# A change to a kernel

A Trainium2 kernel in raw Bass for eight cores. Each change is traced through the code before it is run; then its result is given, and at the end why.

## The inputs

The reference program's inputs, by name, type and shape, before any split over the cores:

~~~text
L0_attn_hidden_states: float32 [1, 8192, 2048]
L0_attn_Wq: float32 [2048, 2048]
L0_attn_Wk: float32 [2048, 2048]
L0_attn_Wv: float32 [2048, 2048]
L0_attn_Wo: float32 [2048, 2048]
L0_attn_bo: float32 [2048]
L0_ffn_w1: float32 [5632, 2048]
L0_ffn_w2: float32 [5632, 2048]
L0_ffn_w3: float32 [2048, 5632]
~~~

## The kernel

This version passes the check below. Parts that the changes do not touch are left out, as marked.

~~~python
import numpy as np
import ml_dtypes
from collections import namedtuple
import concourse.bass as bass
import concourse.mybir as mybir
from concourse.bass_utils import run_bass_kernel_spmd
F32 = mybir.dt.float32
BF16 = mybir.dt.bfloat16
I16 = mybir.dt.int16
AF = mybir.ActivationFunctionType
ALU = mybir.AluOpType
AX = mybir.AxisListType
BF16NP = ml_dtypes.bfloat16
NCORES = 8
T = 1024
S = 8192
D = 2048
FF = 5632
NFC = 44
NDC = 16
NPAIR = 15
NABS = 50
NBLK = 14
CSH = 20.0
NEG = -1.0e9
EPS_LN = 1.0e-5
EPS_Q = 1.0e-8
SWAP = [i ^ 16 for i in range(32)]
Step = namedtuple("Step", "n p qc kt o masked run i last")
Group = namedtuple("Group", "kind p part index")
def plan():
    steps, runs, base = [], [], []
    def add_run(p, qc, kts):
        r = len(runs)
        for i, kt in enumerate(kts):
            d = kt - (qc * 4 if p == 15 else 4 + qc * 4)
            diag = 0 <= d < 4 and not (p == 15 and kt >= 8)
            steps.append(Step(len(steps), p, qc, kt, d * 128 if diag else 0, diag,
                              r, i, i == len(kts) - 1))
        runs.append((p, qc, len(steps) // 2 - 1))
# ... lines 41 to 68 left out
    before, rest = groups[:nbefore], groups[nbefore:]
    points = [(0.0, 0.0), (4.0, 3.2)] + [(base[p] + 2.2, 10.0 * p + 6.0) for p in range(1, 14)]
    points.append((base[14] + 6.0, float(len(rest))))
    def made(b):
        for (b0, g0), (b1, g1) in zip(points, points[1:]):
            if b <= b1:
                return g0 + (g1 - g0) * (b - b0) / (b1 - b0)
        return float(len(rest))
# ... lines 77 to 83 left out
    def turn(kind, x, *blocks):
        for h, b in enumerate(blocks):
            turns.setdefault(b, []).append((kind, x, h))
# ... lines 87 to 89 left out
    for p in range(NPAIR):
        at = []
# ... lines 92 to 99 left out
                turn("g", x, *b)
        elif p < 13:
            t = 4 * p + 4
            if p == 1:
                at += [(3, "stat", t), (4, "stat", t + 1), (9, "stat", t + 2),
                       (11, "stat", t + 3), (12, "norm", t), (14, "norm", t + 1),
                       (17, "norm", t + 2), (19, "norm", t + 3)]
                b = base[1] + 15
            else:
                at += [(4, "stat", t + 2), (6, "stat", t + 3), (7, "stat", t),
                       (8, "stat", t + 1), (11, "norm", t), (13, "norm", t + 1),
                       (14, "norm", t + 2), (16, "norm", t + 3)]
                b = base[p] + 12
            for k in range(4):
                turn("g", t + k, b + 2 * k, b + 2 * k + 1)
        sums = {0: (), 1: ((6, 4), (10, 4), (13, 4)), 6: (), 7: (),
                9: ((1, 4), (3, 4), (5, 4), (10, 4)),
                13: [(i, k % 2) for k, i in enumerate((4, 5, 6, 7, 8, 10, 11, 12))],
                14: [(i, k % 2) for k, i in enumerate((1, 3, 5, 7))]}
        for p1 in (10, 11, 12):
            sums[p1] = ((14, 0), (17, 1))
        for i, k in sums.get(p, ((1, 4), (3, 4), (5, 4), (10, 4), (12, 4))):
            at.append((i, "abs", na))
            room[na] = k
            na += 1
        at.sort(key=lambda u: u[0])
        for i, kind, x in at:
            back.setdefault(base[p] + i, []).append((kind, x))
    assert na == NABS
    return steps, runs, base, before, rest, share, done, back, room, turns
STEPS, RUNS, BASE, BEFORE, REST, SHARE, DONE, BACK, ROOM, TURN = plan()
NBLOCK = len(STEPS) // 2
NITER = NBLOCK + 5
PLACE = {}
NEXT = {}
# ... lines 135 to 140 left out
AFAR = [u for n in range(BASE[8], NITER) for u in BACK.get(n, []) if u[0] == "abs"][0]
GROUPS = BEFORE + REST
DONEAT = {g[:3]: b for b, gs in DONE.items() for g in gs}
ABSAT = {x: b for b, us in BACK.items() for kind, x in us if kind == "abs"}
TURNAT = {u: (b, i) for b, us in TURN.items() for i, u in enumerate(us)}
FIND = {g[:3]: g for g in GROUPS}
MIDDLE = [min(lo + 8, hi) for lo, hi in SHARE]
for (kind, x, h), (b, i) in TURNAT.items():
    assert i < 2 and (kind == "l" or x < 4 or b > DONEAT["vg", x // 4 - 1, 0])
LASTG = {qc: r for r, (p, qc, e) in enumerate(RUNS) if p == 15}
FIRSTG = {qc: r for r, (p, qc, e) in reversed(list(enumerate(RUNS))) if p == 15}
def late():
    at = {}
# ... lines 154 to 165 left out
LATE = late()
WORDER = [x for b in sorted(LATE) for kind, x in LATE[b] if kind == "wo"]
PORDER = [x for x in WORDER if x != 14] + [14]
class Engine:
    def __init__(self):
        self.last = None
class Count:
    def __init__(self, sem, name, table, engine=None):
        self.sem, self.name, self.table, self.engine = sem, name, table, engine
        self.n = 0
    def up(self, step=None, by=1):
        self.n += by
        if step is not None:
            self.table[self.name, step] = self.n
        if self.engine is not None:
            self.engine.last = (self.sem, self.n)
        return self.sem, by
    def at(self, step):
        if "complete" in self.table:
            return self.sem, self.table[self.name, step]
        return self.sem, 1
def build_nc(table):
    nc = bass.Bass(target_bir_lowering=False, dynamic_dma_scratch_size=4096)
    d_xhal = nc.dram_tensor("x_hal", [1536, D], F32, kind="ExternalInput")
    d_xg = nc.dram_tensor("x_glob", [S, D], F32, kind="ExternalInput")
    d_wq = nc.dram_tensor("wq_t", [16, 128, D], F32, kind="ExternalInput")
    d_wk = nc.dram_tensor("wk_t", [16, 128, D], F32, kind="ExternalInput")
    d_wv = nc.dram_tensor("wv_t", [16, 128, D], F32, kind="ExternalInput")
    d_wo = nc.dram_tensor("wo_t", [16, 128, D], F32, kind="ExternalInput")
    d_bo = nc.dram_tensor("bo_bc", [128, D], F32, kind="ExternalInput")
    d_w1 = nc.dram_tensor("w1_t", [NFC, 128, D], F32, kind="ExternalInput")
    d_w2 = nc.dram_tensor("w2_t", [NFC, 128, D], F32, kind="ExternalInput")
    d_w3 = nc.dram_tensor("w3_t", [NFC, 128, D], F32, kind="ExternalInput")
    d_cl = nc.dram_tensor("cos_loc", [128, 1536], BF16, kind="ExternalInput")
    d_sl = nc.dram_tensor("sin_loc", [128, 1536], BF16, kind="ExternalInput")
    d_cg = nc.dram_tensor("cos_glob", [128, S], BF16, kind="ExternalInput")
    d_sg = nc.dram_tensor("sin_glob", [128, S], BF16, kind="ExternalInput")
    d_msk = nc.dram_tensor("triangle", [128, 256], BF16, kind="ExternalInput")
    d_bl = nc.dram_tensor("bias_loc", [128, 24], F32, kind="ExternalInput")
    d_bg = nc.dram_tensor("bias_glob", [128, 128], F32, kind="ExternalInput")
    d_id = nc.dram_tensor("identb", [128, 128], BF16, kind="ExternalInput")
    d_y = nc.dram_tensor("y", [T, D], F32, kind="ExternalOutput")
    d_r1 = nc.dram_tensor("r1", [T, D], F32, kind="Internal")
    from contextlib import ExitStack
    es = ExitStack()
    with es:
        E = es.enter_context
        AB = E(nc.sbuf_tensor("AB", [128, 45056], BF16))
        XA = E(nc.sbuf_tensor("XA", [128, 24576], BF16))
        MID = E(nc.sbuf_tensor("MID", [128, 16384], BF16))
        WQS = E(nc.sbuf_tensor("WQS", [128, 8192], BF16))
        XS = E(nc.sbuf_tensor("XS", [128, 2048], F32))
        AUX = E(nc.sbuf_tensor("AUX", [128, 7168], BF16))
        XL2 = E(nc.sbuf_tensor("XL2", [128, 2048], BF16))
        EXT = E(nc.sbuf_tensor("EXT", [128, 3072], BF16))
        BIA = E(nc.sbuf_tensor("BIA", [128, 152], F32))
        IDE = E(nc.sbuf_tensor("IDE", [128, 128], BF16))
        TRI = E(nc.sbuf_tensor("TRI", [128, 256], BF16))
        ONB = E(nc.sbuf_tensor("ONB", [128, 64], BF16))
        STT = E(nc.sbuf_tensor("STT", [128, 24], F32))
        SM = E(nc.sbuf_tensor("SM", [128, 32], F32))
        BNL = E(nc.sbuf_tensor("BNL", [128, 48], F32))
        AS = E(nc.sbuf_tensor("AS", [128, 88], F32))
        AB32 = AB.bitcast(F32)
        XA32 = XA.bitcast(F32)
        MID32 = MID.bitcast(F32)
# ... lines 232 to 236 left out
        KG = lambda kt: AB[:, 16384 + kt * 128:16384 + (kt + 1) * 128]
        KGB = lambda kt: AB[:, 16384 + kt * 128:16384 + kt * 128 + 512]
        VG = lambda kt: AB[:, 24576 + kt * 128:24576 + (kt + 1) * 128]
        GAO = lambda qc: AB32[:, 16384 + qc * 1024:16384 + qc * 1024 + 512]
        GAD = lambda qc: AB32[:, 16384 + qc * 1024 + 512:16384 + qc * 1024 + 1024]
# ... lines 242 to 245 left out
        QL = lambda p, c0, c1: MID[:, p % 2 * 1024 + c0:p % 2 * 1024 + c1]
        QGL = lambda c0, c1: EXT[:, c0:c1]
        KL = lambda p, c0, c1: MID[:, 2048 + p % 2 * 1536 + c0:2048 + p % 2 * 1536 + c1]
        VL = lambda p, kt: MID[:, 7168 + p % 2 * 1536 + kt * 128:7296 + p % 2 * 1536 + kt * 128]
        EX = lambda n: MID[:, 10240 + n % 4 * 1024:11264 + n % 4 * 1024]
        EX3 = lambda n: EX(n).rearrange("p (h q) -> p h q", h=2)
        XLT3 = lambda x: XLT[x % 2].rearrange("p (h c) -> p h c", h=2)
        XLT = [MID[:, 14336:16384], XL2[:]]
        WQ, WK, WV = WQS[:, 0:2048], WQS[:, 2048:4096], WQS[:, 4096:6144]
        WKG, WVG = WQS[:, 6144:8192], AB[:, 14336:16384]
        WQG = AB[:, 4096:6144]
        CG, SG = EXT[:, 1024:1536], EXT[:, 1536:2048]
        T1, T2 = MID[:, 6144:6656], MID[:, 6656:7168]
        REC = EXT32[:, 1024:1536]
        CL = lambda c0, c1: AUX[:, 4096 + c0:4096 + c1]
        SL = lambda c0, c1: AUX[:, 5632 + c0:5632 + c1]
        RUNBUF = [(AB32[:, 15360:15872], AB32[:, 15872:16384]),
                  (AB32[:, 10240:10752], AB32[:, 14336:14848]),
                  (MID32[:, 1792:2304], MID32[:, 4352:4864])]
        def runbuf(r):
            slot = [p for p in range(NPAIR) if BASE[p] <= RUNS[r][2]][-1]
            return RUNBUF[0 if slot < 10 else 1 if slot < 14 else 2]
        AVS = lambda r: runbuf(r)[0]
        SWP = lambda r: runbuf(r)[1]
        TRI3 = TRI[:].rearrange("p (h q) -> p h q", h=2)
        halves = lambda x: x.rearrange("p (h c) -> p h c", h=2)
        pairs2, pairs3 = AB32[:, 3072:5120], AB32[:, 5120:7168]
        keys = halves(AB32[:, 8192:16384])
        pstage = [halves(XS[:, 0:2048]), halves(AUX32[:, 0:2048]), halves(pairs2),
                  halves(pairs3)]
        def stage(u):
            k = PLACE[u]
            if u[0] == "stat":
                p = u[1] // 4 - 1
            else:
                p = [p for p in range(NPAIR) if ABSAT[u[1]] >= BASE[p]][-1]
            if k == 4:
                return halves(AB32[:, 10240:12288]) if p < 6 else keys[:, :, 1024:2048]
            if k == 2 and p >= 6:
                return keys[:, :, 0:1024]
            if k == 3 and p >= 10:
                return keys[:, :, 1024:2048]
            return pstage[k]
# ... lines 289 to 292 left out
        RG = lambda m: STT[:, 2 + m:3 + m]
        ASR = lambda m: STT[:, 5 + m:6 + m]
        GL = lambda m: STT[:, 8 + m:9 + m]
        SH = lambda tc: STT[:, 16 + tc:17 + tc]
        SX = lambda x, i: SM[:, x % 4 * 8 + i:x % 4 * 8 + i + 1]
        S4 = lambda pp, i: SM[:, pp * 16 + i:pp * 16 + i + 1]
        ONE = EXT32[:, 1024:1152]
        def wo_t(i):
            if i < 4:
                return AB[:, 36864 + i * 2048:36864 + (i + 1) * 2048]
            if i < 8:
                return XA[:, (i - 4) * 2048:(i - 3) * 2048]
            return AB[:, 16384 + (i - 8) * 2048:16384 + (i - 7) * 2048]
        BOBC = AUX32[:, 0:2048]
        APJ = lambda par: XA32[:, 4096 + par * 2048:6144 + par * 2048]
        X4 = lambda par: XA32[:, 8192 + par * 2048:10240 + par * 2048]
        XN = AB[:, 32768:34816]
# ... lines 310 to 313 left out
        WST = lambda k: XS[:, 0:2048] if k == 0 else XA32[:, (k - 1) * 2048:k * 2048]
        AW = lambda k: XA32[:, 6144 + k * 2048:8192 + k * 2048]
        QI = lambda k: (AUX[:, 4096:6144] if k == 0 else AUX[:, 0:2048]).bitcast(I16)
# ... lines 317 to 321 left out
        TMPO = AUX32[:, 3072:3584]
        BST = XA32[:, 11264:11456]
        def acc3(tc, c):
            if c < 2:
                return MID32[:, tc * 1024 + c * 512:tc * 1024 + (c + 1) * 512]
            return WQS32[:, tc * 512:(tc + 1) * 512]
        pSA = E(nc.psum_tensor("pSA", [128, 1024], F32))
        pSB = E(nc.psum_tensor("pSB", [128, 1024], F32))
        pAV = E(nc.psum_tensor("pAV", [128, 512], F32))
        pDN = E(nc.psum_tensor("pDN", [128, 512], F32))
        pG = E(nc.psum_tensor("pG", [128, 512], F32))
        pT = E(nc.psum_tensor("pT", [128, 1024], BF16))
# ... lines 334 to 341 left out
        def sem(name):
            return E(nc.semaphore(name))
        ET, EV, EA = Engine(), Engine(), Engine()
# ... lines 345 to 347 left out
        dcount = lambda name: Count(sem(name), name, table)
# ... lines 349 to 352 left out
        v_nrm, v_gam, v_tr, v_wo = (vcount("v_nrm"), vcount("v_gam"), vcount("v_tr"),
                                    vcount("v_wo"))
        v_r1, v_xn, v_q, v_hid = vcount("v_r1"), vcount("v_xn"), vcount("v_q"), vcount("v_hid")
        v_acc, v_out = vcount("v_acc"), vcount("v_out")
        a_ln, a_exp, a_val, a_den = (acount("a_ln"), acount("a_exp"), acount("a_val"),
                                     acount("a_den"))
        a_gam, a_wo, a_sig, a_out = (acount("a_gam"), acount("a_wo"), acount("a_sig"),
                                     acount("a_out"))
        a_tr = acount("a_tr")
        p_msk = dcount("p_msk")
        l_c, l_cl = dcount("l_c"), dcount("l_cl")
        l_p = [dcount("l_p%d" % k) for k in range(4)]
        l_s = [dcount("l_s%d" % k) for k in range(5)]
        l_wqkv = [dcount("l_wq"), dcount("l_wk"), dcount("l_wv")]
        l_wg = [dcount("l_wgq"), dcount("l_wgk"), dcount("l_wgv")]
        l_swp = dcount("l_swp")
        l_cg, l_bo, l_id = dcount("l_cg"), dcount("l_bo"), dcount("l_id")
        l_wo = [dcount("l_wo%d" % k) for k in range(8)]
        l_x4 = [dcount("l_x40"), dcount("l_x41")]
        l_w12 = [dcount("l_w12%d" % k) for k in range(4)]
        l_aw = [dcount("l_aw%d" % k) for k in range(3)]
        l_w3 = [dcount("l_w30"), dcount("l_w31")]
        l_r1 = [dcount("l_r10"), dcount("l_r11")]
        s_r1 = [dcount("s_r10"), dcount("s_r11")]
        s_o = [dcount("s_o0"), dcount("s_o1")]
        block = E(nc.Block())
        def kt0(g):
            return (g.p + 2) * 4
        def normed(tt):
            return (a_ln if tt < 8 and tt % 2 else v_ln).at(("xlt", "l", tt))
        def left(r):
            return v_nrm.at(r if RUNS[r][0] == 15 else ("left", r))
        def chains(b):
            return [(r, p, qc) for r, p, qc in ended(b) if p < 15 or r == LASTG[qc]]
        def ended(b):
            return [(r, p, qc) for r, (p, qc, e) in enumerate(RUNS) if e + 2 == b]
        def wbuf(n):
            return 0 if n < 4 else n % 4
        def wprev(n):
            if n in (5, 6, 7):
                return None
            return n - 1 if n < 5 else n - 4
# ... lines 395 to 400 left out
        def up_bank(g):
            return banks[up_at[g] % 8]
        def beside(n):
            if n < 4:
                return []
            if n < NFC:
                k = n - 4
                left = 2 * NFC - NABS
                lo, hi = [min(left, (left * x + 34) // 35) for x in (k, k + 1)]
                return [(1, NABS - NFC + j) for j in range(lo, hi)]
            k = n - NFC
            lo, hi = [min(NFC, (44 * x + 38) // 39) for x in (k, k + 1)]
            return [(2, j) for j in range(lo, hi)]
# ... lines 414 to 431 left out
        def _(t):
# ... lines 433 to 492 left out
            def values(*block):
                for s in block:
                    n, p, kt = s.n, s.p, s.kt
                    if s.i == 0 and s.run:
                        t.wait_ge(*left(s.run - 1))
                        if RUNS[s.run - 1][0] < 15:
                            t.wait_ge(*a_den.at(("left", s.run - 1)))
                    if kt % 4 == 0 or s.i == 0:
                        if p < 15:
                            t.wait_ge(*a_val.at(FIND["v", p, kt // 4]))
                        else:
                            t.wait_ge(*a_val.at(FIND["vg", kt // 4 - 2, 0]))
                    t.wait_ge(*(p_msk.at(n) if s.masked else a_exp.at(n)))
                    w = VG(kt) if p == 15 else VL(p, kt)
                    for h in range(2):
                        t.matmul(pAV[h * 64:h * 64 + 64, s.o:512], w[:, h * 64:h * 64 + 64],
                                 EX(n)[:, h * 512 + s.o:h * 512 + 512],
                                 start=(s.i == 0), stop=s.last, tile_position=(0, h * 64))
                for s in block:
                    for h in range(2):
                        c = h * 64 + s.i % 2 * 32
                        if s.i == 1 and s.o:
                            t.matmul(pDN[c:c + 32, :], ONB[:, 32:64],
                                     EX(s.n - 1)[:, h * 512:h * 512 + 512],
                                     start=True, stop=False, tile_position=(0, c))
                        i = t.matmul(pDN[c:c + 32, s.o:512], ONB[:, 0:32],
                                     EX(s.n)[:, h * 512 + s.o:h * 512 + 512],
                                     start=(s.i == 0 or s.i == 1 and s.o == 0),
                                     stop=block[1].last, tile_position=(0, c))
                i.then_inc(*t_av.up(s.n // 2))
            def turned(b, i):
                u = TURN[b][i]
                x, h = u[1], u[2]
                t.wait_ge(*v_ln.at(("xlt",) + u[:2]))
                t.wait_ge(*a_exp.at(2 * b + i))
                for k in range(8):
                    m = t.transpose(pS16[i][:, k * 128:(k + 1) * 128],
                                    XLT[x % 2][:, (h * 8 + k) * 128:(h * 8 + k + 1) * 128],
                                    IDE[:])
                m.then_inc(*t_tr.up(u))
            def turn_whole(tt):
                t.wait_ge(*normed(tt))
                if tt >= 2:
                    t.wait_ge(*a_tr.at(("l", tt - 2)))
                for k in range(16):
                    i = t.transpose(pS16[tt % 2][:, k * 128:(k + 1) * 128],
                                    XLT[tt % 2][:, k * 128:(k + 1) * 128], IDE[:])
                i.then_inc(*t_tr.up(("l", tt)))
# ... lines 541 to 566 left out
            def transposes2(tc):
                for rnd, dst in ((0, pG16), (1, pT)):
                    t.wait_ge(*v_xn.at(tc))
                    if tc:
                        t.wait_ge(*v_tr.at(("f", tc - 1, rnd)))
                    for k in range(8):
                        i = t.transpose(dst[:, k * 128:(k + 1) * 128],
                                        XN[:, (rnd * 8 + k) * 128:(rnd * 8 + k + 1) * 128],
                                        IDE[:])
                    i.then_inc(*t_tr.up(("f", tc, rnd)))
            def wo_product(g, pc):
                tc, hs = divmod(g, 4)
                return t.matmul(banks[g % 6], attn_fm(pc)[:, tc * 128:(tc + 1) * 128],
                                wo_t(pc)[:, hs * 512:(hs + 1) * 512],
                                start=(pc == PORDER[0]), stop=(pc == PORDER[15]))
            t.wait_ge(*left(len(RUNS) - 1))
            t.wait_ge(*a_den.at(("left", len(RUNS) - 1)))
            for i, pc in enumerate(PORDER):
                if i == 0 or WORDER.index(pc) // 2 != WORDER.index(PORDER[i - 1]) // 2:
                    t.wait_ge(*l_wo[WORDER.index(pc) // 2].at("all"))
                if pc == 14:
                    t.wait_ge(*v_nrm.at(len(RUNS) - 1))
                for g in range(6):
                    m = wo_product(g, pc)
                    if i == 15:
                        m.then_inc(*t_wo.up(g))
            t.wait_ge(*v_gam.at(("sum", 0)))
            t.matmul(pG[:, 0:1], ONE, ASR(0), start=True, stop=True).then_inc(*t_gam.up(0))
            for g in range(6, 32):
                t.wait_ge(*v_wo.at(("add", g - 6)))
                for pc in PORDER:
                    m = wo_product(g, pc)
# ... lines 599 to 603 left out
            def consumed(i):
                n, th = up_order[i]
                if n == "gamma":
                    return a_gam.at(th)
                return a_sig.at((n, th)) if n < NFC else v_hid.at((n, th))
            t.wait_ge(*v_tr.at(("f", 3, 1)))
            for i, (n, th) in enumerate(up_order):
                if i < 6:
                    t.wait_ge(*v_wo.at(("add", 26 + (i + 4) % 6)))
                if i == 2:
                    transposes2(6)
# ... lines 615 to 620 left out
                if n == "gamma":
                    t.wait_ge(*v_gam.at(("sum", th)))
                    t.matmul(banks[i % 8][:, 0:1], ONE, ASR(th), start=True,
                             stop=True).then_inc(*t_gam.up(th))
                    continue
                t.wait_ge(*v_q.at(n))
# ... lines 627 to 663 left out
        def _(v):
            def stat(src, key):
                x = key[1]
                for c in range(4):
                    i = v.bn_stats(bnl(x % 2)[:, c * 6:(c + 1) * 6],
                                   src[:, c // 2, c % 2 * 512:c % 2 * 512 + 512])
                i.then_inc(*v_ln.up())
                v.wait_ge(*EV.last)
                v.bn_aggr(SM[:, x % 4 * 8:x % 4 * 8 + 2], bnl(x % 2)).then_inc(
                    *v_ln.up(("var",) + key))
                if key[0] == "l" and x < 8 and x % 2:
                    v.wait_ge(*EV.last)
                    v.tensor_scalar(SX(x, 4), SX(x, 0), -1.0, None,
                                    ALU.mult).then_inc(*v_ln.up(("mean",) + key))
            def norm(src, key):
                x = key[1]
                v.wait_ge(*a_ln.at(("rstd",) + key))
                v.tensor_scalar(XLT3(x), src, SX(x, 0), SX(x, 3), ALU.subtract,
                                ALU.mult).then_inc(*v_ln.up(("xlt",) + key))
            def rope(g):
# ... lines 684 to 700 left out
                src = pF[g.index % 2]
                v.wait_ge(*EV.last)
                v.tensor_tensor(T2, src, sin, ALU.mult).then_inc(*v_rope.up())
                v.tensor_tensor(T1, src, cos, ALU.mult).then_inc(*v_rope.up(("raw", g)))
                v.wait_ge(*EV.last)
                v.stream_shuffle(T2, T2, SWAP).then_inc(*v_rope.up())
                v.wait_ge(*EV.last)
                v.tensor_tensor(dst, T1, T2, ALU.add).then_inc(
                    *v_rope.up(("out", g.kind, g.p, g.part)))
            def absum(src, col, ready, key, axes=AX.X):
                v.wait_ge(*ready)
                v.tensor_reduce(AS[:, col:col + 1], src, axes, ALU.add,
                                apply_absolute_value=True).then_inc(*v_abs.up(key))
            def abs_total(m):
                c0 = 44 if m == 1 else 0
                v.wait_ge(*EV.last)
                v.tensor_reduce(ASR(m), AS[:, c0:c0 + 44], AX.X,
                                ALU.add).then_inc(*v_gam.up(("sum", m)))
            def leave(r, p, qc):
                v.wait_ge(*t_av.at(RUNS[r][2]))
                if p < 15:
                    v.wait_ge(*EV.last)
                    v.tensor_copy(AVS(r), pAV[:]).then_inc(*v_nrm.up(("left", r)))
                    return
                if r == FIRSTG[qc]:
                    v.tensor_copy(GAO(qc), pAV[:]).then_inc(*v_nrm.up())
                    v.tensor_copy(GAD(qc), pDN[:]).then_inc(*v_nrm.up(r))
                else:
                    v.wait_ge(*EV.last)
                    v.tensor_tensor(GAO(qc), GAO(qc), pAV[:], ALU.add).then_inc(*v_nrm.up())
                    v.tensor_tensor(GAD(qc), GAD(qc), pDN[:], ALU.add).then_inc(*v_nrm.up(r))
            v.memset(ONB[:, 0:32], 1.0).then_inc(*v_gam.up())
            v.memset(ONB[:, 32:64], 0.0).then_inc(*v_gam.up())
            v.memset(EPSC, EPS_LN).then_inc(*v_gam.up())
            v.memset(EPS8, EPS_Q).then_inc(*v_gam.up("ones"))
            def local_stat(tt):
                v.wait_ge(*l_p[tt % 4].at(tt))
                stat(pstage[tt % 4], ("l", tt))
            def local_norm(tt):
                if tt == 11:
                    v.wait_ge(*t_tr.at(("l", 9, 1)))
                elif tt >= 2:
                    v.wait_ge(*t_tr.at(("l", tt - 2)))
                norm(pstage[tt % 4], ("l", tt))
            for tt in range(12):
                if tt >= 4 and tt < 12 and (tt - 4) % 2 and tt - 4 < 8:
# ... lines 747 to 759 left out
            for b in range(NITER):
# ... lines 761 to 765 left out
                for kind, x in BACK.get(b, []):
                    if kind == "abs":
                        absum(stage((kind, x)), x, l_s[PLACE[kind, x]].at((kind, x)), x, AX.XY)
                    elif kind == "lnorm":
                        local_norm(x)
                    elif kind == "stat":
                        v.wait_ge(*l_s[PLACE[kind, x]].at((kind, x)))
                        stat(stage((kind, x)), ("g", x))
                    else:
                        v.wait_ge(*t_tr.at(("g", x - 2, 1) if x >= 2 else ("l", x + 10, 1)))
                        norm(stage(("stat", x)), ("g", x))
                for r, p, qc in chains(b - 2):
                    v.wait_ge(*a_den.at(r))
                    v.tensor_tensor(attn(p, qc), AVS(r) if p < 15 else GAO(qc), REC,
                                    ALU.mult).then_inc(*v_nrm.up(r if p < 15 else ("g", qc)))
                for r, p, qc in chains(b - 1):
                    v.wait_ge(*l_swp.at(r))
                    v.wait_ge(*EV.last)
                    v.tensor_tensor(REC, REC if p < 15 else GAD(qc), SWP(r),
                                    ALU.add).then_inc(*v_nrm.up(("sum", r)))
            v.wait_ge(*EV.last)
            v.memset(ONE, 1.0).then_inc(*v_gam.up())
            abs_total(0)
            def quantise(src, m, tmp, dst, key, free):
                v.wait_ge(*EV.last)
                v.tensor_scalar(tmp, src, RG(m), -1.0, ALU.mult,
                                ALU.max).then_inc(*v_q.up(("staged", key)))
                if free is not None:
                    v.wait_ge(*free)
                v.wait_ge(*EV.last)
                v.tensor_scalar(dst, tmp, 1.0, None, ALU.min).then_inc(*v_q.up(key))
            def quant12(n):
                v.wait_ge(*l_w12[wbuf(n)].at(n))
                if n in (0, NFC):
                    v.wait_ge(*a_gam.at(n // NFC))
                quantise(WST(wbuf(n)), n // NFC, QI(n % 2 if n >= 4 else 0), w12q(n), n,
                         t_up.at((n - 4, 1)) if n >= 4 else None)
            def add_bias(tc, hs):
                g = tc * 4 + hs
                pp = tc % 2
                v.wait_ge(*t_wo.at(g))
                v.wait_ge(*EV.last)
                v.scalar_tensor_tensor(
                    APJ(pp)[:, hs * 512:(hs + 1) * 512], banks[g % 6], 1.0,
                    BOBC[:, hs * 512:(hs + 1) * 512], ALU.mult, ALU.add,
                    accum_out=S4(pp, hs)).then_inc(*v_wo.up(("add", g)))
            def ap_mean(tc):
                pp = tc % 2
                v.wait_ge(*EV.last)
                v.tensor_reduce(S4(pp, 4), SM[:, pp * 16:pp * 16 + 4], AX.X,
                                ALU.add).then_inc(*v_wo.up())
                v.wait_ge(*EV.last)
                v.tensor_scalar(S4(pp, 5), S4(pp, 4), -1.0 / D, None,
                                ALU.mult).then_inc(*v_wo.up(("mean", tc)))
            def r1_tile(tc):
                pp = tc % 2
                v.wait_ge(*a_wo.at(("rstd", tc)))
                v.wait_ge(*EV.last)
                v.wait_ge(*l_x4[pp].at(tc))
                v.scalar_tensor_tensor(X4(pp), APJ(pp), S4(pp, 8), X4(pp),
                                       ALU.mult, ALU.add,
                                       accum_out=S4(pp, 10)).then_inc(*v_r1.up(tc))
                v.tensor_scalar(SH(tc), S4(pp, 5), S4(pp, 8), None,
                                ALU.mult).then_inc(*v_r1.up())
                v.wait_ge(*EV.last)
                v.tensor_scalar(S4(pp, 11), S4(pp, 10), -1.0 / D, None,
                                ALU.mult).then_inc(*v_r1.up(("mean", tc)))
            def xn_tile(tc):
                pp = tc % 2
                v.wait_ge(*a_wo.at(("rstd2", tc)))
                v.wait_ge(*EV.last)
                if tc:
                    v.wait_ge(*t_tr.at(("f", tc - 1, 1)))
                v.tensor_scalar(XN, X4(pp), S4(pp, 11), S4(pp, 14), ALU.add,
                                ALU.mult).then_inc(*v_xn.up(tc))
            def xln2_tile(tc):
                for rnd, src in ((0, pG16), (1, pT)):
                    v.wait_ge(*t_tr.at(("f", tc, rnd)))
                    v.wait_ge(*EV.last)
                    v.tensor_copy(mid3[:, rnd * 8:(rnd + 1) * 8, tc * 128:(tc + 1) * 128],
                                  src[:]).then_inc(*v_tr.up(("f", tc, rnd)))
# ... lines 847 to 869 left out
            def hidden(n, th):
                h = hid(n - NFC)[:, th * 512:(th + 1) * 512]
                v.wait_ge(*t_up.at((n, th)))
                v.wait_ge(*a_sig.at((n - NFC, th)))
                v.tensor_tensor(h, up_bank((n, th)), h, ALU.mult).then_inc(*v_hid.up((n, th)))
# ... lines 875 to 916 left out
            for c in range(3):
# ... lines 918 to 920 left out
                for tc in range(0, 8, 2):
                    v.wait_ge(*t_dn.at((c, 7 if c == 2 else tc)))
                    v.wait_ge(*EV.last)
                    v.tensor_copy(acc3(tc, c), banks[tc][:]).then_inc(*v_acc.up((c, tc)))
                while done < (place[c + 1, 3] + 1 if c < 2 else len(units)):
                    quant3(done)
                    done += 1
                for tc in range(8):
                    if tc % 2:
                        v.wait_ge(*a_out.at(("acc", c, tc)))
                    else:
                        v.wait_ge(*EV.last)
                    v.bn_stats(BST[:, tc * 24 + c * 6:tc * 24 + (c + 1) * 6],
                               acc3(tc, c)).then_inc(*v_out.up())
            for tc in range(8):
                pp = tc % 2
                v.wait_ge(*t_dn.at((3, tc)))
                v.wait_ge(*EV.last)
                v.bn_stats(BST[:, tc * 24 + 18:tc * 24 + 24],
                           banks[tc][:]).then_inc(*v_out.up())
                v.wait_ge(*EV.last)
                v.bn_aggr(SM[:, pp * 16:pp * 16 + 2],
                          BST[:, tc * 24:(tc + 1) * 24]).then_inc(*v_out.up(("var", tc)))
                v.wait_ge(*a_out.at(tc))
                v.wait_ge(*EV.last)
                v.scalar_tensor_tensor(S4(pp, 4), S4(pp, 0), S4(pp, 3), SH(tc), ALU.mult,
                                       ALU.subtract).then_inc(*v_out.up())
                v.wait_ge(*EV.last)
                for c in range(4):
                    src = acc3(tc, c) if c < 3 else banks[tc][:]
# ... lines 951 to 954 left out
                for c in range(4):
                    v.wait_ge(*EV.last)
                    o = W3S(pp)[:, c * 512:(c + 1) * 512]
                    v.tensor_tensor(o, o, acc3(tc, c) if c < 3 else TMPO,
                                    ALU.add).then_inc(*v_out.up(("out", tc, c)))
        @block.scalar
        def _(a):
            def rstd(key):
                x = key[1]
                a.wait_ge(*v_ln.at(("var",) + key))
                a.activation(SX(x, 2), SX(x, 1), AF.Ln, bias=EPSC).then_inc(*a_ln.up())
                a.wait_ge(*EA.last)
                a.activation(SX(x, 3), SX(x, 2), AF.Exp,
                             scale=-0.5).then_inc(*a_ln.up(("rstd",) + key))
            def value(g):
                a.wait_ge(*t_prj.at(g))
                if len(g.kind) == 2:
                    if g.p == 10:
                        a.wait_ge(*v_nrm.at([r for r in range(len(RUNS))
                                             if RUNS[r][0] < 10][-1]))
                    dst = AB[:, 24576 + kt0(g) * 128:24576 + kt0(g) * 128 + 512]
                else:
                    if g.p >= 2:
                        a.wait_ge(*t_av.at([e for p, qc, e in RUNS
                                            if p == g.p - 2 and qc == 1][0]))
                    c0 = 7168 + g.p % 2 * 1536 + g.part * 512
                    dst = MID[:, c0:c0 + 512]
                a.activation(dst, pF[g.index % 2], AF.Copy).then_inc(*a_val.up(g))
            def inverse(r):
                a.wait_ge(*EA.last)
                a.activation(REC, REC, AF.Ln).then_inc(*a_den.up())
                a.wait_ge(*EA.last)
                a.activation(REC, REC, AF.Exp, scale=-1.0).then_inc(*a_den.up(r))
            a.wait_ge(*v_gam.at("ones"))
            def turn_local(tt):
                a.wait_ge(*t_tr.at(("l", tt)))
                a.activation(xa3[:, :, tt * 128:(tt + 1) * 128],
                             pS16[tt % 2].rearrange("p (d t) -> p d t", d=16),
                             AF.Copy).then_inc(*a_tr.up(("l", tt)))
            def turn_half(b, i):
                u = TURN[b][i]
                kind, x, h = u
                if kind == "g" and x >= 4 and x % 4 == 0 and h == 0:
                    a.wait_ge(*t_prj.at(FIND["vg", x // 4 - 1, 0]))
                a.wait_ge(*t_tr.at(u))
                x3, c0 = (xg3, x % 4 * 128) if kind == "g" else (xa3, x * 128)
                a.activation(x3[:, h * 8:(h + 1) * 8, c0:c0 + 128],
                             pS16[i][:, 0:1024].rearrange("p (d t) -> p d t", d=8),
                             AF.Copy).then_inc(*a_tr.up(u))
            for tt in range(12):
                rstd(("l", tt))
                if tt < 8 and tt % 2:
                    a.wait_ge(*v_ln.at(("mean", "l", tt)))
                    a.wait_ge(*EA.last)
                    a.activation(SX(tt, 5), SX(tt, 4), AF.Identity,
                                 scale=SX(tt, 3)).then_inc(*a_ln.up())
                    if tt >= 2:
                        a.wait_ge(*t_tr.at(("l", tt - 2)))
                    a.wait_ge(*EA.last)
                    a.activation(XLT3(tt), pstage[tt % 4], AF.Identity, bias=SX(tt, 5),
                                 scale=SX(tt, 3)).then_inc(*a_ln.up(("xlt", "l", tt)))
# ... lines 1016 to 1019 left out
                if tt == 6:
                    value(BEFORE[0])
            used = None
            a.wait_ge(*l_c.at("all"))
            for b in range(NITER):
                for r, p, qc in ended(b):
                    if p < 15:
                        a.wait_ge(*t_av.at(RUNS[r][2]))
                        if used is not None:
                            a.wait_ge(*v_nrm.at(used))
                        a.activation(REC, pDN[:], AF.Copy).then_inc(*a_den.up(("left", r)))
                if b < NBLOCK:
                    for s in STEPS[2 * b:2 * b + 2]:
                        n = s.n
                        a.wait_ge(*t_sc.at(n))
                        if b >= 2 and n % 2 == 0:
                            a.wait_ge(*t_av.at(b - 2))
                        a.activation(EX3(n)[:, :, s.o:512], pS3[n % 2][:, :, s.o:512], AF.Exp,
                                     bias=(bg_c if s.p == 15 else bl_c)(s.qc, s.kt),
                                     scale=0.125).then_inc(*a_exp.up(n))
                for r, p, qc in chains(b - 2):
                    a.wait_ge(*v_nrm.at(("sum", r)))
                    inverse(r)
                    used = r if p < 15 else ("g", qc)
                if b == 0:
                    value(BEFORE[4])
                early = [g for g in DONE.get(b, [])
                         if 16 * (REST.index(g) + 1) <= MIDDLE[b] and g.kind[0] == "v"]
                for g in early:
                    value(g)
                if b in TURN:
# ... lines 1051 to 1059 left out
            def gamma(m, src):
                a.wait_ge(*t_gam.at(m))
                a.wait_ge(*EA.last)
                a.activation(GL(m), src, AF.Ln, scale=1.0 / (float(FF) * D),
                             bias=EPS8).then_inc(*a_gam.up())
                a.wait_ge(*EA.last)
                a.activation(RG(m), GL(m), AF.Exp, scale=-1.0).then_inc(*a_gam.up(m))
            gamma(0, pG[:, 0:1])
            for tc in range(8):
                pp = tc % 2
                a.wait_ge(*v_wo.at(("mean", tc)))
                a.wait_ge(*EA.last)
                a.activation(JUNK4, APJ(pp), AF.Square, bias=S4(pp, 5),
                             accum_out=S4(pp, 6)).then_inc(*a_wo.up())
                a.wait_ge(*EA.last)
                a.activation(S4(pp, 7), S4(pp, 6), AF.Ln, bias=EPSC,
                             scale=1.0 / D).then_inc(*a_wo.up())
                a.wait_ge(*EA.last)
                a.activation(S4(pp, 8), S4(pp, 7), AF.Exp,
                             scale=-0.5).then_inc(*a_wo.up(("rstd", tc)))
                a.wait_ge(*v_r1.at(("mean", tc)))
                a.wait_ge(*EA.last)
                a.activation(JUNK4, X4(pp), AF.Square, bias=S4(pp, 11),
                             accum_out=S4(pp, 12)).then_inc(*a_wo.up())
                a.wait_ge(*EA.last)
                a.activation(S4(pp, 13), S4(pp, 12), AF.Ln, bias=EPSC,
                             scale=1.0 / D).then_inc(*a_wo.up())
                a.wait_ge(*EA.last)
                a.activation(S4(pp, 14), S4(pp, 13), AF.Exp,
                             scale=-0.5).then_inc(*a_wo.up(("rstd2", tc)))
# ... lines 1090 to 1101 left out
            for c in range(3):
                for tc in range(1, 8, 2):
                    a.wait_ge(*t_dn.at((c, 7 if c == 2 else tc)))
                    a.wait_ge(*EA.last)
                    a.activation(acc3(tc, c), banks[tc][:],
                                 AF.Copy).then_inc(*a_out.up(("acc", c, tc)))
            for tc in range(8):
                pp = tc % 2
                a.wait_ge(*v_out.at(("var", tc)))
                a.wait_ge(*EA.last)
                a.activation(S4(pp, 2), S4(pp, 1), AF.Ln,
                             bias=EPSC).then_inc(*a_out.up())
                a.wait_ge(*EA.last)
                a.activation(S4(pp, 3), S4(pp, 2), AF.Exp,
                             scale=-0.5).then_inc(*a_out.up(tc))
        @block.gpsimd
        def _(g):
            srcs = (d_wq, d_wk, d_wv)
            def pair_weight(k, p):
                g.dma_start((WQ, WK, WV)[k], srcs[k].ap()[p, :, :]).then_inc(
                    *l_wqkv[k].up(p, 16))
# ... lines 1123 to 1132 left out
            def mask(s):
                x = EX3(s.n)[:, :, s.o:s.o + 128]
                g.wait_ge(*a_exp.at(s.n))
                g.tensor_tensor(x, x, TRI3, ALU.mult).then_inc(*p_msk.up(s.n))
            for b in range(NITER):
# ... lines 1138 to 1141 left out
                for kind, x in LATE.get(b, []):
# ... lines 1143 to 1148 left out
                    elif kind == "wo":
# ... lines 1150 to 1158 left out
                        if x in (10, 14):
                            g.wait_ge(*v_nrm.at([r for r in range(len(RUNS))
                                                 if RUNS[r][0] < 14][-1]))
                        g.dma_start(wo_t(x), d_wo.ap()[x, :, :]).then_inc(
# ... lines 1163 to 1167 left out
        def _(y):
            def pload(tt):
                y.dma_start(pstage[tt % 4], halves(d_xhal.ap()[tt * 128:(tt + 1) * 128, :])
                            ).then_inc(*l_p[tt % 4].up(tt, 16))
            def sload(u):
                if u is None:
                    return
                kind, x = u
                if kind == "stat":
                    src = d_xg.ap()[1024 + x * 128:1152 + x * 128, :]
                else:
                    src = (d_w1 if x < NFC else d_w2).ap()[x % NFC, :, :]
                y.dma_start(stage(u), halves(src)).then_inc(*l_s[PLACE[u]].up(u, 16))
# ... lines 1181 to 1187 left out
            for dst, src in ((CL(0, 1536), d_cl.ap()), (SL(0, 1536), d_sl.ap())):
                y.dma_start(dst, src).then_inc(*l_cl.up("all", 16))
            for tt in range(10):
                y.wait_ge(*normed(tt))
                if tt < 8:
                    pload(tt + 4)
                else:
                    sload(("stat", tt - 8))
            sload(("abs", 0))
            summed_run = None
            for b in range(NITER):
                if b == BASE[8] - 2:
                    sload(AFAR)
                for r, p, qc in chains(b):
                    y.wait_ge(*(a_den.at(("left", r)) if p < 15 else v_nrm.at(r)))
                    if summed_run is not None:
                        y.wait_ge(*v_nrm.at(("sum", summed_run)))
                    summed_run = r
                    den = REC if p < 15 else GAD(qc)
                    for k in range(4):
                        h = k ^ 1
                        y.dma_start(SWP(r)[k * 32:k * 32 + 32, :],
                                    den[h * 32:h * 32 + 32, :]).then_inc(*l_swp.up(r, 16))
                for kind, x in BACK.get(b, []):
                    if kind == "lnorm":
                        y.wait_ge(*normed(x))
                        sload(("stat", x - 8))
                    elif kind == "norm":
                        y.wait_ge(*v_ln.at(("xlt", "g", x)))
                        sload(NEXT.get(("stat", x)))
                    elif kind == "abs":
                        y.wait_ge(*v_abs.at(x))
                        if NEXT.get(("abs", x)) != AFAR:
                            sload(NEXT.get(("abs", x)))
            y.wait_ge(*v_abs.at(NABS - 1))
            y.dma_start(BOBC, d_bo.ap()).then_inc(*l_bo.up("all", 16))
            y.wait_ge(*t_prj.at(REST[-1]))
# ... lines 1225 to 1227 left out
            def wload12(n):
                if n and wprev(n) is not None:
                    y.wait_ge(*v_q.at(("staged", wprev(n))))
                y.dma_start(WST(wbuf(n)), (d_w2 if n >= NFC else d_w1).ap()[n % NFC, :, :]
                            ).then_inc(*l_w12[wbuf(n)].up(n, 16))
            def aload(a):
                m, j = summed[a]
                if a >= 3:
                    y.wait_ge(*v_abs.at(("up",) + summed[a - 3]))
                y.dma_start(AW(a % 3), (d_w3 if m == 2 else d_w2).ap()[j, :, :]).then_inc(
                    *l_aw[a % 3].up(a, 16))
# ... lines 1239 to 1260 left out
            def wload3(i):
                c, u = units[i]
                if i >= 2:
                    y.wait_ge(*v_q.at(("staged", ("w3",) + units[i - 2])))
                elif i == 0:
                    y.wait_ge(*v_q.at(("staged", 84)))
                else:
                    y.wait_ge(*v_q.at(87))
                y.dma_start(
                    W3S(i % 2).rearrange("p (j c) -> p j c", j=4),
                    d_w3.ap()[u * 4:(u + 1) * 4, :, c * 512:(c + 1) * 512].rearrange(
                        "j p c -> p j c")).then_inc(*l_w3[i % 2].up((c, u), 16))
# ... lines 1273 to 1296 left out
ORDER = np.concatenate([np.arange(0, 16), np.arange(32, 48),
                        np.arange(16, 32), np.arange(48, 64)])
def _rope_tables(pos):
    inv = 1.0 / (10000.0 ** (np.arange(0, 64, 2, dtype=np.float64) / 64.0))
    ang = pos[None, :].astype(np.float64) * inv[:, None]
    ang64 = np.concatenate([ang, ang], 0)[ORDER]
    c = np.cos(ang64)
    s = np.sin(ang64) * np.where(ORDER < 32, 1.0, -1.0)[:, None]
    c = np.concatenate([c, c], 0).astype(np.float32)
    s = np.concatenate([s, s], 0).astype(np.float32)
    return c.astype(BF16NP), s.astype(BF16NP)
# ... lines 1308 to 1319 left out
    def qkv_tiles(W):
        t = W.reshape(16, 128, 16, 128).transpose(0, 3, 2, 1)
        return np.ascontiguousarray(t).reshape(16, 128, 2048)
# ... lines 1323 to 1328 left out
    def ffn_tiles(w):
        t = w.reshape(44, 128, 16, 128).transpose(0, 3, 2, 1)
        return np.ascontiguousarray(t).reshape(44, 128, 2048)
# ... lines 1332 to 1356 left out
        for qc in range(2):
# ... lines 1358 to 1381 left out
~~~

## The check

Each version is built for the chip and then run in the instruction-level simulator with its race detector on. The run must end, and the outputs must be finite and agree with the reference within bounds. A version can fail by a data race, a semaphore race, a deadlock, NaN or inf, wrong values, a read of memory that it has not written, or a refusal by the build. The simulator fills memory that was never written with NaN and refuses most reads of bytes that still belong to an earlier tile. The race detector takes semaphore waits and drains, with what follows from them, as order. Queue order serves between TensorE's matmuls and transposes, except in the row-tile case below; on another engine it does not order a compute instruction's write after an earlier compute instruction's read, whatever the distance. It also counts as data races, when nothing orders them, two engines on one PSUM bank and 32-partition quadrant, reads included; two matmuls from different row tiles of one tiling mode into one bank and quadrant; and two Pool instructions in which different Q7 cores both read or both write the same 16 partitions, the cores being counted from each operand's start partition. A wait on an engine's compute instruction covers its earlier compute instructions. Most reads of SBUF or PSUM bytes last written under another tensor's name are refused, padding included.

## Change 1, to the kernel above

~~~diff
--- before.py
+++ after.py
@@ -19,7 +19,7 @@
 NFC = 44
 NDC = 16
 NPAIR = 15
-NABS = 50
+NABS = 45
 NBLK = 14
 CSH = 20.0
 NEG = -1.0e9
@@ -106,19 +106,18 @@
                        (17, "norm", t + 2), (19, "norm", t + 3)]
                 b = base[1] + 15
             else:
-                at += [(4, "stat", t + 2), (6, "stat", t + 3), (7, "stat", t),
-                       (8, "stat", t + 1), (11, "norm", t), (13, "norm", t + 1),
+                at += [(5, "stat", t + 2), (6, "stat", t + 3), (7, "stat", t),
+                       (10, "stat", t + 1), (11, "norm", t), (13, "norm", t + 1),
                        (14, "norm", t + 2), (16, "norm", t + 3)]
                 b = base[p] + 12
             for k in range(4):
                 turn("g", t + k, b + 2 * k, b + 2 * k + 1)
-        sums = {0: (), 1: ((6, 4), (10, 4), (13, 4)), 6: (), 7: (),
-                9: ((1, 4), (3, 4), (5, 4), (10, 4)),
+        sums = {0: (), 1: ((5, 4), (8, 4), (13, 4)), 6: (), 7: (),
                 13: [(i, k % 2) for k, i in enumerate((4, 5, 6, 7, 8, 10, 11, 12))],
                 14: [(i, k % 2) for k, i in enumerate((1, 3, 5, 7))]}
         for p1 in (10, 11, 12):
-            sums[p1] = ((14, 0), (17, 1))
-        for i, k in sums.get(p, ((1, 4), (3, 4), (5, 4), (10, 4), (12, 4))):
+            sums[p1] = ((15, 0), (17, 1))
+        for i, k in sums.get(p, ((1, 4), (3, 4), (9, 4), (12, 4))):
             at.append((i, "abs", na))
             room[na] = k
             na += 1
@@ -259,14 +258,11 @@
         REC = EXT32[:, 1024:1536]
         CL = lambda c0, c1: AUX[:, 4096 + c0:4096 + c1]
         SL = lambda c0, c1: AUX[:, 5632 + c0:5632 + c1]
-        RUNBUF = [(AB32[:, 15360:15872], AB32[:, 15872:16384]),
-                  (AB32[:, 10240:10752], AB32[:, 14336:14848]),
-                  (MID32[:, 1792:2304], MID32[:, 4352:4864])]
+        RUNBUF = [AB32[:, 15360:15872], AB32[:, 10240:10752], MID32[:, 1792:2304]]
         def runbuf(r):
             slot = [p for p in range(NPAIR) if BASE[p] <= RUNS[r][2]][-1]
             return RUNBUF[0 if slot < 10 else 1 if slot < 14 else 2]
-        AVS = lambda r: runbuf(r)[0]
-        SWP = lambda r: runbuf(r)[1]
+        AVS = lambda r: runbuf(r)
         TRI3 = TRI[:].rearrange("p (h q) -> p h q", h=2)
         halves = lambda x: x.rearrange("p (h c) -> p h c", h=2)
         pairs2, pairs3 = AB32[:, 3072:5120], AB32[:, 5120:7168]
@@ -365,7 +361,6 @@
         l_s = [dcount("l_s%d" % k) for k in range(5)]
         l_wqkv = [dcount("l_wq"), dcount("l_wk"), dcount("l_wv")]
         l_wg = [dcount("l_wgq"), dcount("l_wgk"), dcount("l_wgv")]
-        l_swp = dcount("l_swp")
         l_cg, l_bo, l_id = dcount("l_cg"), dcount("l_bo"), dcount("l_id")
         l_wo = [dcount("l_wo%d" % k) for k in range(8)]
         l_x4 = [dcount("l_x40"), dcount("l_x41")]
@@ -508,17 +503,10 @@
                         t.matmul(pAV[h * 64:h * 64 + 64, s.o:512], w[:, h * 64:h * 64 + 64],
                                  EX(n)[:, h * 512 + s.o:h * 512 + 512],
                                  start=(s.i == 0), stop=s.last, tile_position=(0, h * 64))
-                for s in block:
                     for h in range(2):
-                        c = h * 64 + s.i % 2 * 32
-                        if s.i == 1 and s.o:
-                            t.matmul(pDN[c:c + 32, :], ONB[:, 32:64],
-                                     EX(s.n - 1)[:, h * 512:h * 512 + 512],
-                                     start=True, stop=False, tile_position=(0, c))
-                        i = t.matmul(pDN[c:c + 32, s.o:512], ONB[:, 0:32],
-                                     EX(s.n)[:, h * 512 + s.o:h * 512 + 512],
-                                     start=(s.i == 0 or s.i == 1 and s.o == 0),
-                                     stop=block[1].last, tile_position=(0, c))
+                        i = t.matmul(pDN[h * 64:h * 64 + 64, s.o:512], ONB[:, 0:64],
+                                     EX(n)[:, h * 512 + s.o:h * 512 + 512],
+                                     start=(s.i == 0), stop=s.last, tile_position=(0, h * 64))
                 i.then_inc(*t_av.up(s.n // 2))
             def turned(b, i):
                 u = TURN[b][i]
@@ -729,8 +717,7 @@
                     v.wait_ge(*EV.last)
                     v.tensor_tensor(GAO(qc), GAO(qc), pAV[:], ALU.add).then_inc(*v_nrm.up())
                     v.tensor_tensor(GAD(qc), GAD(qc), pDN[:], ALU.add).then_inc(*v_nrm.up(r))
-            v.memset(ONB[:, 0:32], 1.0).then_inc(*v_gam.up())
-            v.memset(ONB[:, 32:64], 0.0).then_inc(*v_gam.up())
+            v.memset(ONB[:], 1.0).then_inc(*v_gam.up())
             v.memset(EPSC, EPS_LN).then_inc(*v_gam.up())
             v.memset(EPS8, EPS_Q).then_inc(*v_gam.up("ones"))
             def local_stat(tt):
@@ -776,13 +763,9 @@
                         norm(stage(("stat", x)), ("g", x))
                 for r, p, qc in chains(b - 2):
                     v.wait_ge(*a_den.at(r))
+                    v.wait_ge(*EV.last)
                     v.tensor_tensor(attn(p, qc), AVS(r) if p < 15 else GAO(qc), REC,
                                     ALU.mult).then_inc(*v_nrm.up(r if p < 15 else ("g", qc)))
-                for r, p, qc in chains(b - 1):
-                    v.wait_ge(*l_swp.at(r))
-                    v.wait_ge(*EV.last)
-                    v.tensor_tensor(REC, REC if p < 15 else GAD(qc), SWP(r),
-                                    ALU.add).then_inc(*v_nrm.up(("sum", r)))
             v.wait_ge(*EV.last)
             v.memset(ONE, 1.0).then_inc(*v_gam.up())
             abs_total(0)
@@ -982,8 +965,6 @@
                 a.activation(dst, pF[g.index % 2], AF.Copy).then_inc(*a_val.up(g))
             def inverse(r):
                 a.wait_ge(*EA.last)
-                a.activation(REC, REC, AF.Ln).then_inc(*a_den.up())
-                a.wait_ge(*EA.last)
                 a.activation(REC, REC, AF.Exp, scale=-1.0).then_inc(*a_den.up(r))
             a.wait_ge(*v_gam.at("ones"))
             def turn_local(tt):
@@ -1027,7 +1008,7 @@
                         a.wait_ge(*t_av.at(RUNS[r][2]))
                         if used is not None:
                             a.wait_ge(*v_nrm.at(used))
-                        a.activation(REC, pDN[:], AF.Copy).then_inc(*a_den.up(("left", r)))
+                        a.activation(REC, pDN[:], AF.Ln).then_inc(*a_den.up(("left", r)))
                 if b < NBLOCK:
                     for s in STEPS[2 * b:2 * b + 2]:
                         n = s.n
@@ -1037,8 +1018,11 @@
                         a.activation(EX3(n)[:, :, s.o:512], pS3[n % 2][:, :, s.o:512], AF.Exp,
                                      bias=(bg_c if s.p == 15 else bl_c)(s.qc, s.kt),
                                      scale=0.125).then_inc(*a_exp.up(n))
-                for r, p, qc in chains(b - 2):
-                    a.wait_ge(*v_nrm.at(("sum", r)))
+                for r, p, qc in chains(b - 1):
+                    if p == 15:
+                        a.wait_ge(*v_nrm.at(r))
+                        a.wait_ge(*v_nrm.at(used))
+                        a.activation(REC, GAD(qc), AF.Ln).then_inc(*a_den.up())
                     inverse(r)
                     used = r if p < 15 else ("g", qc)
                 if b == 0:
@@ -1194,20 +1178,9 @@
                 else:
                     sload(("stat", tt - 8))
             sload(("abs", 0))
-            summed_run = None
             for b in range(NITER):
                 if b == BASE[8] - 2:
                     sload(AFAR)
-                for r, p, qc in chains(b):
-                    y.wait_ge(*(a_den.at(("left", r)) if p < 15 else v_nrm.at(r)))
-                    if summed_run is not None:
-                        y.wait_ge(*v_nrm.at(("sum", summed_run)))
-                    summed_run = r
-                    den = REC if p < 15 else GAD(qc)
-                    for k in range(4):
-                        h = k ^ 1
-                        y.dma_start(SWP(r)[k * 32:k * 32 + 32, :],
-                                    den[h * 32:h * 32 + 32, :]).then_inc(*l_swp.up(r, 16))
                 for kind, x in BACK.get(b, []):
                     if kind == "lnorm":
                         y.wait_ge(*normed(x))
~~~

### Trace

1. Hunks in order.
- `NABS` 50 to 45: AS columns, `beside`.
- Slot schedule: stat positions for p >= 2, abs positions and rooms; touches `l_s`, `v_abs`, stage buffers.
- `RUNBUF` keeps only the AVS part; `SWP` and `l_swp` go.
- `values`: pDN becomes two 64-column tiles with `ONB[:, 0:64]`.
- ONB memset becomes one write of 1.0.
- Vector: multiply gains `v.wait_ge(*EV.last)`; the swap-sum loop goes.
- Scalar: `inverse` loses Ln; REC is `Ln(pDN)` on leaving; inversion moves to `chains(b - 1)`, with `Ln(GAD)` for p == 15.
- Sync: the swap DMAs and their waits go.

2. Does `assert na == NABS` hold? Slot 0: 0. Slot 1: 3. Slots 2, 3, 4, 5, 8, 9 take the default 4: 24. Slots 6, 7: 0. Slots 10 to 12: 2 each, 6. Slot 13: 8. Slot 14: 4. The total is 45. The old total was 3 + 25 + 4 + 6 + 8 + 4 = 50, so the method agrees with the passing constant.

3. Are all 88 columns of AS still written? Back sums write columns 0 to 44, the last from `d_w2` row 0. `abs_total(0)` needs 0 to 43. `beside` has `left = 88 - 45 = 43`; at k = 0, lo = 34 // 35 = 0 and hi = 77 // 35 = 2; at x = 35, (1505 + 34) // 35 = 43. Rows `1 + j` for j = 0..42 give 1..43, hence columns 45 to 87. No gap and no double. The lines that consume `summed` are partly left out; `aload` itself still waits for the use three places back.

4. Do moved stats reuse `bnl(x % 2)` too soon on VectorE? The order remains t+2, t+3, t, t+1, parities 0, 1, 0, 1. Before stat t writes parity 0, stat t+3 has executed `v.wait_ge(*EV.last)` on its own bn_stats, which covers bn_aggr of t+2. The last stat is at +10 and its norm at +13, so the order stat, rstd, norm survives.

5. Does slot 9's abs at +12 in room 4 meet another use? For p >= 6 room 4 is `keys[:, :, 1024:2048]`, the same bytes as room 3 from p >= 10. If room 3 follows x % 4 (the PLACE lines are left out), its preceding user is stat t+3 of slot 9, whose norm is at +16. Sync reaches that load only after `y.wait_ge(*v_abs.at(x))` for +12, earlier in its own stream. Rooms 0 and 1 in slots 10 to 12: norms at 11 and 13, abs at 15 and 17, next stats at +7 and +10 of the following slot. Each load is issued after the wait for the preceding reader in BACK order.

6. Is pDN completely and correctly summed? At s.i = 0, `start` is true and the columns begin at s.o. pAV uses the same start and columns, so an offset there would spoil pAV already; the old special case applied to s.i = 1 only. Later steps accumulate on 128..511 or all columns. Rows h*64 to h*64+63 each hold head h's whole denominator, matching pAV's rows, so no swap is needed. The Trainium skill says a first matmul clears bits over the bank in the quadrants it writes; the heads use quadrants 0-1 and 2-3, so neither clears the other. Both have K = 128, so there is one row tile. The variable `i` is the last pDN matmul of the block, and `t_av` still rises after all reads of EX.

7. Is a new run's first pDN write ordered after the old read? `values` waits `left(s.run - 1)` and, for a local run, `a_den.at(("left", ...))`, now attached to the Ln that reads pDN. Both precede the first pDN matmul. For p == 15, `v_nrm.at(r)` is on the instruction that reads pDN. At the end, the output products wait for the same pair.

8. Who writes ONB columns 32 to 63 before use? `v.memset(ONB[:], 1.0)` covers all 64. ScalarE waits `v_gam.at("ones")` before its exps, and TensorE waits for those exps, so ONB is complete.

9. Can REC be overwritten early? Take a local run ending at block e. Scalar: Ln at e+2, Exp at e+3 after `EA.last`. Vector: `a_den.at(r)` and multiply at e+4. A following local run ending at e+4 does its Ln at e+6 after `v_nrm.at(used)`, with used set at e+3. An Ln between e+2 and e+3 would need a run one block long. The old chain held REC from e+2 to the inverse at e+4, with the overwriting copy placed before it in a block; it therefore needed local run ends at least three blocks apart, so this spacing exists even though the plan's lists are left out.

10. The global case: `a.wait_ge(*v_nrm.at(r))` covers GAD's last add, `v_nrm.at(used)` covers the last REC reader, then Ln, then `inverse` waits `EA.last`. If the global run ends two blocks after a local one, the local multiply is in vector block e_g + 2 and the scalar wait in e_g + 3. Could that be a cycle? Vector's multiply needs a scalar Exp already issued and earlier VectorE and TensorE work, and no printed line returns to the waiting scalar instruction. Both inputs of Ln and its sums are positive, since the own-chunk diagonal is included.

11. Does the vector multiply lose an order? It dropped the path through `l_swp`; `a_den.at(r)` covers REC, and the added `EV.last` covers AVS, GAO and earlier vector accesses. The next AVS write in `leave` also waits `EV.last`. Operands are SBUF for the multiply; ScalarE may read PSUM for Ln.

12. Which sync orders left with the swap DMAs? The load in the block loop without its own wait is `if b == BASE[8] - 2: sload(AFAR)`, over keys and values of kt 16 to 31. Sync formerly passed `a_den` waits up to that block. What remains are waits on `v_ln` for the norms of slots 6 and 7. VectorE reaches those after the `leave` calls of earlier blocks, each of which waits `t_av`, and TensorE runs in order, so score reads are covered too. kt 28 to 31 belong to the group with p = 5 (`kt0` = 28), finished before the turn of x = 24 starts at base[5] + 12. Where its last use falls the printed lines do not show; `plan` is partly left out. Other stage loads in the block loop wait on a norm or a sum directly, and in VectorE order these follow the leaves of earlier blocks.

13. Were other users of the removed SWP space dependent on it? Value group p = 10 waits for the last run below 10, weights 10 and 14 for the last run below 14; both are on multiplies that still exist. Fewer DMAs write there, so these waits remain sufficient.

14. Weighing: counts close, the denominator layout is consistent, and REC has an ordered owner at each stage. The riskiest access is the AFAR load after the removed sync waits, closed by the `v_ln` norm waits of slots 6 and 7; next is REC reuse, closed by `v_nrm.at(used)`. The residual doubt lies in left-out scheduling lines. The forecast is a pass.

Verdict before the run: it passes the check (chance of passing: 77 in 100).

### Result

The version passed the check. It also gave the right result on a Trainium2 chip.

## Why change 1 passed

A near version failed with a data race:

~~~text
RaceCondition: Single-core race (core 0)
READ(MID) without proper synchronization with prior op WRITE(MID) which is DVE instruction #926, but this READ is only synchronized with DVE instructions through #925.
Prior Instruction I-18041 : DVE TensorCopy out=[dt.float32@MID_set+1792:[[8192, 128], [1, 512]]] in=[dt.float32@pAV_set:[[512, 128], [1, 512]]]  update:S[v_nrm]++1
Current Instruction I-18043 : DVE TensorTensor out=[dt.bfloat16@AB_set+14848:[[45056, 128], [1, 512]]] in=[dt.float32@MID_set+1792:[[8192, 128], [1, 512]], dt.float32@EXT_set+1024:[[1536, 128], [1, 512]]] op=AluOpType.mult  update:S[v_nrm]++1
~~~

From that version to this one:

~~~diff
--- before.py
+++ after.py
@@ -20,5 +20,5 @@
 NDC = 16
 NPAIR = 15
-NABS = 50
+NABS = 45
 NBLK = 14
 CSH = 20.0
@@ -107,17 +107,16 @@
                 b = base[1] + 15
             else:
-                at += [(4, "stat", t + 2), (6, "stat", t + 3), (7, "stat", t),
-                       (8, "stat", t + 1), (11, "norm", t), (13, "norm", t + 1),
+                at += [(5, "stat", t + 2), (6, "stat", t + 3), (7, "stat", t),
+                       (10, "stat", t + 1), (11, "norm", t), (13, "norm", t + 1),
                        (14, "norm", t + 2), (16, "norm", t + 3)]
                 b = base[p] + 12
             for k in range(4):
                 turn("g", t + k, b + 2 * k, b + 2 * k + 1)
-        sums = {0: (), 1: ((6, 4), (10, 4), (13, 4)), 6: (), 7: (),
-                9: ((1, 4), (3, 4), (5, 4), (10, 4)),
+        sums = {0: (), 1: ((5, 4), (8, 4), (13, 4)), 6: (), 7: (),
                 13: [(i, k % 2) for k, i in enumerate((4, 5, 6, 7, 8, 10, 11, 12))],
                 14: [(i, k % 2) for k, i in enumerate((1, 3, 5, 7))]}
         for p1 in (10, 11, 12):
-            sums[p1] = ((14, 0), (17, 1))
-        for i, k in sums.get(p, ((1, 4), (3, 4), (5, 4), (10, 4), (12, 4))):
+            sums[p1] = ((15, 0), (17, 1))
+        for i, k in sums.get(p, ((1, 4), (3, 4), (9, 4), (12, 4))):
             at.append((i, "abs", na))
             room[na] = k
@@ -765,4 +764,5 @@
                 for r, p, qc in chains(b - 2):
                     v.wait_ge(*a_den.at(r))
+                    v.wait_ge(*EV.last)
                     v.tensor_tensor(attn(p, qc), AVS(r) if p < 15 else GAO(qc), REC,
                                     ALU.mult).then_inc(*v_nrm.up(r if p < 15 else ("g", qc)))
~~~

The place most easily broken is the vector multiply that closes a run: `v.tensor_tensor(attn(p, qc), AVS(r) if p < 15 else GAO(qc), REC, ALU.mult)` in the loop over `chains(b - 2)`. Its AVS operand was written by VectorE itself, in `v.tensor_copy(AVS(r), pAV[:])`. The older kernel had the swap-sum before the multiply, and that sum carried `v.wait_ge(*EV.last)`, which covered the copy. The change removes that loop, wait included.

`a_den.at(r)` does not replace it: ScalarE's Ln and Exp depend on pDN and REC. For a run ending at block e, the exps of block e + 3 come before its inverse and wait `t_av.at(b - 2)`, and TensorE's block e + 1 waits `left(r)`, so that chain does pass the AVS copy. Past the last block there are no exps, so for the last run nothing on that path waits for the copy. The added `v.wait_ge(*EV.last)` before the multiply waits for VectorE's latest counted instruction, and by the check's rule that covers earlier ones.

The near version lacks that line. Its message names the pair: TensorCopy I-18041, DVE instruction #926, writes MID_set+1792, the third `RUNBUF`; TensorTensor I-18043 reads it, synchronized only through #925. The deciding rule is the detector's, shown by the message: VectorE queue order does not order this read after the write. The Trainium skill agrees for the chip: its VectorE page says DRAIN does not make a same-engine read-after-write safe.

The trace in hindsight. The forecast was right. Step 11 decided it: it saw the path through `l_swp` go and named `EV.last` as covering AVS. Step 14 ranked the AFAR load and REC reuse as riskiest, above the AVS read that actually broke in the near version. Two details are false, without effect on the forecast. In step 5, slot 13 has no stats (`elif p < 13`), so after slot 12 the next users of rooms 0 and 1 are the sums at +4 and +5 of slot 13. In step 6, masked steps can also start at column 256 or 384, since the offset is `d * 128` with d up to 3. Steps 3, 5, 9, 12 and 13 leaned on left-out lines of the plan, PLACE or the abs consumers; the pass settles the ordering doubts of steps 5, 9 and 12 for this schedule in the simulator, and the chip run gave the right result as well.

To carry over. When a removed step between a VectorE write and a later VectorE read carried the `EV.last` wait, check that the reader gets its own wait on VectorE's count; a wait on another engine serves only if that engine's chain passes the write.
